# A change to a kernel

A Trainium2 kernel in raw Bass. Each change is traced through the code before it is run; then its result is given, and at the end why.

## The inputs

From the reference program:

~~~python
kernel_name = 'mk_vit_tower_d1_tok_img768_r4_0978e2'
~~~

The reference program's inputs, by name, type and shape:

~~~text
x: float32 [64, 3, 224, 224]
L0_tok_W: float32 [192, 768]
L0_tok_b: float32 [192]
L0_tok_class_token: float32 [1, 192]
L0_tok_pos_embed: float32 [197, 192]
L0_attn_w_qkv: float32 [192, 576]
L0_attn_w_proj: float32 [192, 192]
L0_attn_b_proj: float32 [192]
L0_ffn_router_w: float32 [8, 192]
L0_ffn_w1: float32 [8, 192, 768]
L0_ffn_b1: float32 [8, 768]
L0_ffn_w2: float32 [8, 768, 192]
L0_ffn_b2: float32 [8, 192]
~~~

## The kernel

This version passes the check below. Parts that the changes do not touch are left out, as marked.

~~~python
from contextlib import ExitStack
import numpy as np
import concourse.bass as bass
from concourse import mybir
F32 = mybir.dt.float32
F16 = mybir.dt.float16
BF16 = mybir.dt.bfloat16
U16 = mybir.dt.uint16
U32 = mybir.dt.uint32
I32 = mybir.dt.int32
ALU = mybir.AluOpType
ACT = mybir.ActivationFunctionType
# ... lines 13 to 16 left out
D = 192
DIN = CHANS * PATCH * PATCH
KIN = DIN // 128
HEADS, DH = 12, 16
REACH = 6
TOKENS = IMGS * SEQ
WINDOWS, QUERIES, KEYS = 8, 30, 42
TRIO, QUADS = 3, 4
VKEYS, VCOLS = TRIO * KEYS, HEADS * (DH + 1)
SPAN = WINDOWS * QUERIES
ROWS = SPAN // 2
BLOCKS = -(-TOKENS // SPAN)
GROUPS = -(-BLOCKS // 2)
KEY_WIDTH = SPAN + 2 * REACH
H_RING, QK_RING, RING = 6, 3, 4
TAB_PARTS, TAB_ROWS = 110, 440
assert QUERIES + 2 * REACH == KEYS and TRIO * QUADS == HEADS and TAB_ROWS >= SEQ - 1 + SPAN
EXPERTS, FF = 8, 768
MF = FF // 128
WS = 64.0
EPS = 1e-5
MASKED = -1e30
CHOSEN = 2
NUMBER_AT = 2 * D
WEIGHT_AT = NUMBER_AT + 2
PAYLOAD = WEIGHT_AT + 2 * EXPERTS
BATCH = 384
PARTS = BATCH // 128
UPS = 4
REGION = TOKENS + BATCH
SPARE = EXPERTS * REGION
BATCHES = (CHOSEN * TOKENS + EXPERTS * (BATCH - 1)) // BATCH
# ... lines 49 to 60 stand in the diff
PART_AT = (0, 5, 11, COUNTS_READ, STEPS)
STACK = [list(range(128)), list(range(128, 192)) + list(range(64)), list(range(64, 192))]
PRODUCTS = [(0, 0, 0), (1, 1, 0), (2, 2, 0), (0, 0, 1), (1, 1, 1)]
def need(eng, sem, value):
    if not isinstance(value, int) or value > 0:
        eng.wait_ge(sem, value)
# ... lines 67 to 72 left out
def runs(t, behind):
    return behind <= t < BLOCKS + behind
# ... lines 75 to 90 left out
def vit_tower(nc, xt, w_embed, bias_tab, pos, w_qk, w_v, w_p, b_p, router, w1, b1, w2, b2,
# ... lines 92 to 96 left out
    with ExitStack() as ctx:
# ... lines 98 to 111 left out
        base = [sb(f"base{k}", [1, EXPERTS + 1], F32)[:] for k in range(2)]
# ... lines 113 to 137 left out
        region_end = [sb(f"region_end{k}", [128, EXPERTS], F32) for k in range(2)]
# ... lines 139 to 159 left out
        table_space = [stage1[:].rearrange("p a c -> p (a c)")[0:1], after_keys[0:1, PARTS * PAYLOAD // 2:]]
# ... lines 161 to 169 left out
        bias2 = [space[:, xT_cols + at:xT_cols + at + D] for space, at in ((tabs[:], 0), (norm_side[:], 0), (wqk_both[:], 0), (wqk_both[:], D))]
# ... lines 171 to 175 left out
        weight = [sb(f"weight{k}", [128, PARTS], F32) for k in range(4)]
# ... lines 177 to 181 left out
        on = sb("on", [128, 2, D], F32)
# ... lines 183 to 209 left out
        up = [near[:, 0:BATCH], scores[:, 0, 0:BATCH], scores[:, 1, 0:BATCH], token_bank[:, 0:BATCH], far[:, 0:BATCH], mixed[:, 0:BATCH]]
        down = qk[:, 0:PARTS, 0:D]
# ... lines 212 to 222 left out
        s_sent = [sem(f"sent{k}") for k in range(RING)]
        s_rows = [sem(f"rows_in{k}") for k in range(4)]
        s_xT = [sem(f"xT_in{k}") for k in range(4)]
        s_added = [sem(f"added{k}") for k in range(2)]
        SENT, ADDED = 16 * 2 * CHOSEN, 16 * PARTS
        KDMA, VDMA = 16 * HEADS, 16 * TRIO
        def key_halves(h, block):
            chunk, at = (1, DH * h) if h < 8 else (2, 64 + DH * (h - 8))
# ... lines 231 to 237 stand in the diff
        def last(u, back=0):
            return isinstance(u, int) and u >= BATCHES - 1 - back
# ... lines 240 to 243 left out
        def _(sp):
            sp.dma_start(we[:], w_embed).then_inc(s["first_in"], 16)
            for dst, src in ((bias_rows, bias_tab), (pos_rows, pos)):
                sp.dma_start(dst, src).then_inc(s["rows_in"], 16)
            sp.dma_start(patches[0][:], xt[0]).then_inc(s_patch[0], 16)
            for dst, src in ((identf[:], ident),
                             (weights32["wqk"], w_qk), (weights32["wv"], w_v),
                             (weights32["wp"], w_p), (weights32["wr"], router), (above32, above), (token_at[:], token_no)):
                sp.dma_start(dst, src).then_inc(s["load_c"], 16)
            sp.dma_start(region_end[0][:], region_at).then_inc(s["load_c"], 16)
            for dst, src in ((number, numbers), (base[0], base_at)):
                sp.dma_start(dst, src).then_inc(s["numbers_in"], 16)
# ... lines 256 to 270 left out
            sp.dma_start(out[TOKENS:TOKENS + BATCH, :].rearrange("(p r) c -> p (r c)", r=PARTS), zero_rows).then_inc(s["zeros_out"], 16)
            def load(u, k):
                row = sp.value_load(batch_row[0:1, u:u + 1] if isinstance(u, int) else batch_row[0:1, bass.ds(u, 1)], min_val=0, max_val=SPARE)
                sp.dma_start(xT[k], sorted_dram[bass.ds(row, BATCH), 0:NUMBER_AT].bitcast(F16), transpose=True).then_inc(s_xT[k], 16)
                sp.dma_start(rows[k][:], sorted_dram[bass.ds(row, BATCH), NUMBER_AT:PAYLOAD].rearrange("(r p) c -> p r c", r=PARTS))\
                  .then_inc(s_rows[k], 16)
                sp.dma_start(bias2[k], b2[bass.ds(expert_of(sp, u), 1), :, :].rearrange("a p d -> (a p) d")).then_inc(s_rows[k], 16)
            def load_behind(u, k):
                need(sp, s["up_done"], MF * (u - 1))
                need(sp, s["meta_set"], u - 1)
                need(sp, s["biased"], u - 1)
# ... lines 282 to 293 stand in the diff
                    sp.wait_ge(s["qk_lo_set"], min(a + 2, BLOCKS))
                    need(sp, s["scored"], 2 * a)
                    for h in range(8 if a < BLOCKS - 3 else HEADS):
# ... lines 297 to 302 stand in the diff
                    need(sp, s["h1_set"], t - 1)
                    load_tab(t)
                if runs(t, 2):
# ... lines 306 to 311 stand in the diff
                    sp.wait_ge(s["v_out"], 16 * min(a + 2, BLOCKS))
                    need(sp, s["pv_done"], a)
                    for r in range(TRIO):
                        src = bass.AP(v_handle, SPAN * a * VCOLS + r * QUADS * (DH + 1),
                                      [[VCOLS, KEYS], [QUERIES * VCOLS, WINDOWS], [1, QUADS * (DH + 1)]])
                        cols = slice(r * QUADS * (DH + 1), (r + 1) * QUADS * (DH + 1))
# ... lines 318 to 333 stand in the diff
            pipeline(sp, body)
            for u in range(7, WIDE_FROM - 1):
                load_behind(u, u % 4)
            sp.wait_ge(s["fill_in"], 16)
            sp.dma_start(sorted_dram[SPARE:SPARE + BATCH, :].rearrange("(p r) c -> p r c", r=PARTS), fill_rows).then_inc(s["filled"], 16)
            sp.wait_ge(s["end_set"], 1)
            for e in range(EXPERTS):
                at = sp.value_load(end_i[0:1, e:e + 1], min_val=e * REGION, max_val=e * REGION + TOKENS)
# ... lines 342 to 345 left out
            for r in range(RING):
                sp.wait_ge(s_sent[r], SENT * len(range(r, BLOCKS, RING)))
            sp.wait_ge(s["table_step"], TABLE_STEPS)
# ... lines 349 to 355 left out
        def _(pool):
# ... lines 357 to 370 left out
            def add_rows(u, k, p):
                pool.wait_ge(s["y_set"], u + 1)
# ... lines 373 to 376 left out
                pool.tensor_tensor(carrier[:, 1:2], carrier[:, 0:1], carrier[:, 0:1], ALU.mult).then_inc(s["carried"], 1)
                for n in range(PARTS):
                    pool.indirect_dma_start(out=out, out_offset=bass.IndirectOffsetOnAxis(ap=token[k][:, n:n + 1], axis=0),
                                            in_=y[k % 2][:, n, :], in_offset=None, compute_op=ALU.add).then_inc(s_added[k % 2], 16)
            def rsqrt(mv, rs, number, n_th):
                pool.wait_ge(s["aggr" + number], n_th)
                pool.tensor_tensor(mv[:, :, 1], mv[:, :, 1], eps[0:ROWS, :], ALU.add).then_inc(s["var" + number], 1)
                pool.wait_ge(s["var" + number], n_th)
                need(pool, s["normed" + number], n_th - 1)
                pool.tensor_tensor(rs[:], mv[:, :, 1], half_pow[0:ROWS, :], ALU.pow).then_inc(s["rstd" + number], 1)
            def scatter(block, n):
                ring, rows = block // 2 % (RING // 2), tile_rows(block, n)
                for j in range(CHOSEN):
                    at = place[ring][0:rows, 2 * (block % 2) + n, j:j + 1]
                    pool.indirect_dma_start(out=sorted_dram, out_offset=bass.IndirectOffsetOnAxis(ap=at, axis=0),
# ... lines 392 to 397 stand in the diff
                    dst = payload[:, at:at + 2, :].bitcast(F16)
                    pool.tensor_tensor(dst[:, :, D:2 * D], xn2[:], dst[:, :, 0:D], ALU.subtract).then_inc(s["lo2"], 1)
                if t > BLOCKS + 1:
                    u = t - BLOCKS - 2
                    if u == 0:
                        pool.wait_ge(s["h2_out"], 16 * EARLY_BLOCKS)
                        pool.wait_ge(s["zeros_out"], 16)
                    add_rows(u, u % 4, u // 4)
                if t >= BLOCKS:
                    if runs(t, 5):
# ... lines 408 to 414 stand in the diff
                    need(pool, s["turned1"], f)
# ... lines 416 to 428 stand in the diff
                add_rows(u, u % 4, u // 4)
            pool.wait_ge(s["h2_out"], 16 * (BLOCKS + 1))
            batch_pipeline(pool, add_rows)
            for k in range(2):
                pool.wait_ge(s_added[k], ADDED * ((BATCHES + 1 - k) // 2))
        @block.scalar
        def _(act):
# ... lines 436 to 439 left out
            for name, w in weights32.items():
                act.mul(weights16[name][0][:], w, WS).then_inc(s["weights"], 1)
            act.wait_ge(s["setup1"], 32)
            for row in (0, 32):
                act.mul(bp[row:row + 1, :], bp32[row:row + 1, :], WS).then_inc(s["weights"], 1)
            def pieces(bank):
                return bank[:].bitcast(F16)[:, 0:6 * ROWS].rearrange("p (n c r) -> p n c r", n=2, c=3)
            def gelu(u, k, m):
                if m == 0:
                    if isinstance(u, int) and u == 0:
                        act.wait_ge(s["table_step"], EARLY_STEPS)
                    act.wait_ge(s["meta_set"], u + 1)
                act.wait_ge(s["up_done"], MF * u + m + 1)
                need(act, s["lo_done"], MF // 2 * (u - 1) + m // 2 + 1)
                act.activation(act_out[:, m, :], bank_of(u, m), ACT.Gelu, bias=bias[k % 2][:, m:m + 1], scale=1.0 / WS).then_inc(s["gelu_done"], 1)
            def body(t):
                f, g, a, c, d, b = t, t - 1, t - 3, t - 4, t - 5, t - 6
                v = t - BLOCKS
                def early(*chunks):
                    for m in chunks:
                        if v >= 0:
                            gelu(v, v % 4, m)
                e, piece = expert_piece(t + 1)
                if piece == 0:
                    if e == 0:
                        act.wait_ge(s["setup2"], 2)
# ... lines 466 to 473 stand in the diff
                    act.wait_ge(s["qk_lo_set"], min(a + 2, BLOCKS))
                    need(act, s["scored"], 2 * a)
                    for h in range(8, HEADS):
                        act.dma_start(*key_halves(h, a)).then_inc(s["k_diag_set"], 16)
                def exponentials():
                    act.wait_ge(s["shifted"], 2 * (c + 1))
                    act.activation(flat, flat, ACT.Exp, scale=DH ** -0.5 / (WS * WS)).then_inc(s["exp_set"], 1)
                def high_routed():
                    act.wait_ge(s["normed2"], b + 1)
                    need(act, s_sent[b % RING], SENT * (b // RING))
                    at = 2 * (b % RING)
                    act.copy(payload[:, at:at + 2, 0:D].bitcast(F16), xn2[:]).then_inc(s["hi2"], 1)
                grp, due = groups(t, 8)
                def second_share():
                    act.wait_ge(s["step"], STEPS * grp + PART_AT[1] + 2)
                    act.activation(ratio[:], second[:], ACT.Exp).then_inc(s["weighed"], 1)
                def features():
                    act.wait_ge(s["turned1"], g + 1)
                    need(act, s["v_done"], g)
                    act.copy(xT1.rearrange("p c (n r) -> p n c r", n=2), pieces(token_bank)).then_inc(s["xT_set"], 1)
                def attended():
                    act.wait_ge(s["o_turned"], d + 1)
                    need(act, s["proj_done"], d)
                    act.copy(oT[:].rearrange("p c (x q) -> p c x q", q=QUERIES),
                             far[:].bitcast(F16)[:, 0:6 * 128].rearrange("p (c x r) -> p c x r", c=3, r=32)[:, :, :, 0:QUERIES]).then_inc(s["oT_set"], 1)
                def routed_features():
                    act.wait_ge(s["turned2"], b + 1)
                    need(act, s["routed"], b)
                    act.copy(xT2[:].rearrange("p n c r -> p (n c r)"), token_bank[:].bitcast(F16)[:, 0:6 * ROWS]).then_inc(s["xT2_set"], 1)
                def probabilities():
                    need(act, s["pv_done"], c)
                    for n in range(2):
                        act.wait_ge(s["prob_turned"], 2 * c + n + 1)
                        act.copy(pT[:, n].rearrange("p m q -> p (m q)"), scores[0:VKEYS, n, :]).then_inc(s["p_set"], 1)
                if v < 0:
                    if runs(t, 4):
                        exponentials()
                    if runs(t, 6):
                        high_routed()
                    if due:
                        second_share()
                    if runs(t, 1):
                        features()
                    if runs(t, 5):
                        attended()
                    if runs(t, 6):
# ... lines 520 to 547 stand in the diff
                if runs(t, 6):
                    act.wait_ge(s["routed"], b + 1)
                    if b % 2 == 0:
                        need(act, s["marks_set"], b // 2)
# ... lines 552 to 559 stand in the diff
                    act.copy(qk16[g % QK_RING][:, :, 0, REACH:REACH + SPAN], qk[:, 0:3, 0:SPAN]).then_inc(s["qk_hi_set"], 1)
                    act.wait_ge(s["v_done"], g + 1)
                    need(act, s["v_out"], 16 * g)
# ... lines 563 to 569 stand in the diff
                    act.copy(xs1[:, :, 0:D], xn1[:]).then_inc(s["hi1"], 1)
                if runs(t, 5):
                    act.wait_ge(s["h2_set"], d + 1)
                    at = SPAN * d
                    if d < BLOCKS - 1:
                        act.dma_start(out[at:at + SPAN, :].rearrange("(n p) c -> p n c", n=2), h2[:]).then_inc(s["h2_out"], 16)
                    else:
                        for n in range(2):
                            rows = tile_rows(d, n)
                            act.dma_start(out[at + ROWS * n:at + ROWS * n + rows, :], h2[0:rows, n, :]).then_inc(s["h2_out"], 16)
                if piece == 0:
                    act.wait_ge(s["staged"], 32 * (e + 1))
                    act.mul(w1s[0][:, e, 0, :], stage1[:, 0, :], WS).then_inc(s["split_hi"], 1)
                if piece == 1:
                    act.mul(w1s[0][:, e, 1:3, :], stage1[:, 1:3, :], WS).then_inc(s["split_hi"], 1)
                if piece == 2:
                    act.mul(w2s[0][:, e], stage2[:], WS).then_inc(s["split_hi"], 1)
# ... lines 587 to 601 left out
        def _(dve):
            dve.wait_ge(s["rows_in"], 32)
            dve.tensor_tensor(bias_rows, bias_rows, pos_rows, ALU.add).then_inc(s["tab_set"], 1)
# ... lines 605 to 621 left out
            def route_steps(grp, part):
                gk, ring, tiles = grp % 2, grp % (RING // 2), 2 * min(2, BLOCKS - 2 * grp)
                count = [PART_AT[part]]
                def then(ins):
                    count[0] += 1
                    ins.then_inc(s["step"], 1)
                    dve.wait_ge(s["step"], STEPS * grp + count[0])
# ... lines 629 to 638 left out
                if part == 1:
# ... lines 640 to 644 left out
                    dve.tensor_tensor(marks[:], chosen[0][:], chosen[1][:], ALU.add).then_inc(s["marks_set"], 1)
# ... lines 646 to 650 left out
                if part == 3:
# ... lines 652 to 659 left out
                    for j, share in enumerate((best, ratio)):
                        then(dve.scalar_tensor_tensor(out=scaled[j][:], in0=chosen[j][:], scalar=1.0, in1=over_experts(share),
                                                      op0=ALU.mult, op1=ALU.mult))
                    mine = payload[:, 4 * ring:4 * ring + tiles, :]
                    then(dve.tensor_tensor(mine[:, :, WEIGHT_AT:PAYLOAD].bitcast(F32), scaled[0][:, 0:tiles], scaled[1][:, 0:tiles], ALU.add))
                    then(dve.tensor_scalar(mine[:, :, NUMBER_AT:WEIGHT_AT].bitcast(U32).rearrange("p n c -> p (n c)"), token_at[:, 0:tiles], 0.0, None, ALU.add))
                    then(dve.tensor_scalar(token_at[:], token_at[:], 2.0 * SPAN, None, ALU.add))
                assert count[0] == PART_AT[part + 1], count[0]
            steps = [0]
            def then(ins):
# ... lines 670 to 682 stand in the diff
                then(dve.tensor_scalar(count_i, count_i, float(THIRD_UP), None, ALU.mult))
                then(dve.tensor_scalar(count_i, count_i, THIRD_SHIFT, None, ALU.logical_shift_right))
# ... lines 685 to 690 stand in the diff
                then(dve.tensor_tensor(step_up, first[:, 1:], first[:, 0:EXPERTS + 1], ALU.subtract))
                each = number[:, 0:slots]
                then(dve.tensor_tensor(begun, each.unsqueeze(2).to_broadcast(MAP), begins.unsqueeze(1).to_broadcast(MAP), ALU.is_ge))
                then(dve.tensor_reduce(total, begun[:, :, 1:EXPERTS], AX.X, ALU.add))
                then(dve.tensor_scalar(batch_expert[:, first_slot:first_slot + slots], total, 0.0, None, ALU.add))
                then(dve.tensor_tensor(begun, begun, step_up.unsqueeze(1).to_broadcast(MAP), ALU.mult))
                then(dve.tensor_reduce(total, begun, AX.X, ALU.add))
# ... lines 698 to 706 stand in the diff
                then(dve.memset(taken[:, EXPERTS:], 0.0))
                then(dve.scalar_tensor_tensor(out=base[1], in0=taken, scalar=float(BATCH), in1=base[0], op0=ALU.mult, op1=ALU.add))
                assert steps[0] == EARLY_STEPS, steps[0]
            def meta(u, k, p):
                e = expert_of(dve, u)
                dve.wait_ge(s_rows[k], 32 * (p + 1))
                need(dve, s["gelu_done"], MF * (u - 1))
                dve.tensor_scalar(bias[k % 2][:], b1s[:, bass.ds(e, 1), :].rearrange("p a m -> p (a m)"), 0.0, None, ALU.add)
                dve.tensor_scalar(weight[k][:], rows[k][:, :, WEIGHT_AT - NUMBER_AT:].bitcast(F32)[:, :, bass.ds(e, 1)].rearrange("p n a -> p (n a)"),
                                  0.0, None, ALU.add)
                dve.tensor_copy(token[k][:], rows[k][:, :, 0:WEIGHT_AT - NUMBER_AT].bitcast(U32).rearrange("p n a -> p (n a)"))\
                   .then_inc(s["meta_set"], 1)
            def split(u, k, j):
                m = slice(2 * j, 2 * j + 2)
                dve.wait_ge(s["gelu_done"], MF * u + 2 * j + 2)
                need(dve, s["down_done"], u - 1)
# ... lines 723 to 746 stand in the diff
                if v == 0:
                    dve.wait_ge(s["b1_in"], 16)
                    meta(0, 0, 0)
                if due:
                    route_steps(grp, 1)
                if v >= 0:
                    split(v, v % 4, 0)
                if runs(t, 0):
                    dve.wait_ge(s["embedded"], f + 1)
                    dve.wait_ge(s_tab[f % 2], nth_load(f))
                    dve.tensor_tensor(h1[f % H_RING][:], near[0:ROWS, 0:2 * D].rearrange("p (n c) -> p n c", n=2), tab[f % 2][:],
                                      ALU.add).then_inc(s["h1_set"], 1)
                    dve.wait_ge(s["h1_set"], f + 1)
# ... lines 760 to 762 left out
                if t == 0:
# ... lines 764 to 769 left out
                    dve.scalar_tensor_tensor(out=bp[32:33, :], in0=bp32[32:33, :], scalar=WS, in1=bp[32:33, :],
                                             op0=ALU.mult, op1=ALU.subtract).then_inc(s["setup2"], 1)
                if due:
                    route_steps(grp, 2)
                    route_steps(grp, 3)
                    if grp == GROUPS - 1:
# ... lines 776 to 781 stand in the diff
                if e is not None:
                    dve.wait_ge(s["split_hi"], PIECES * e + piece + 1)
                    if piece == 2:
                        ins = dve.scalar_tensor_tensor(out=w2s[1][:, e], in0=stage2[:], scalar=WS, in1=w2s[0][:, e], op0=ALU.mult, op1=ALU.subtract)
                    else:
                        ins = dve.scalar_tensor_tensor(out=w1s[1][:, e, piece, :], in0=stage1[:, piece, :], scalar=WS, in1=w1s[0][:, e, piece, :],
                                                       op0=ALU.mult, op1=ALU.subtract)
# ... lines 789 to 803 left out
                if runs(t, 5):
                    dve.wait_ge(s["proj_done"], d + 1)
                    need(dve, s["h2_out"], 16 * d)
                    dve.scalar_tensor_tensor(out=h2[:].rearrange("p n c -> p (n c)"), in0=far[0:ROWS, 0:2 * D], scalar=1.0 / WS,
# ... lines 808 to 815 stand in the diff
                    dve.reciprocal(rden[:], o[:, :, :, DH]).then_inc(s["den_set"], 1)
                    dve.wait_ge(s["den_set"], c + 1)
# ... lines 818 to 830 stand in the diff
                        dve.tensor_reduce(mx[:, n], scores[:, n, 0:HEADS * KEYS].rearrange("p (h c) -> p h c", c=KEYS), AX.X, ALU.max)\
                           .then_inc(s["max_set"], 1)
                    need(dve, s["prob_turned"], 2 * a)
                    for n in range(2):
# ... lines 835 to 840 stand in the diff
                    split(u + 1, (u + 1) % 4, j)
                finish(u, u % 4, u // 4)
            def late(u, k, p):
                if not last(u):
                    for j in range(MF // 2):
                        split(u + 1, k + 1, j)
                finish(u, k, p)
            batch_pipeline(dve, late)
        @block.tensor
        def _(pe):
            def turn(src, dst, place):
                rows = src.shape[0]
                for n in range(2):
                    for c in range(3):
                        at = place(n, c)
                        ins = pe.transpose(dst[:, at:at + rows], src[:, n, 128 * c:128 * c + 128], ident16[0:rows, 0:rows])
                return ins
            def up_chunk(u, k, p, e, m):
                if m == 0:
                    pe.wait_ge(s_xT[k], 16 * (p + 1))
                if not isinstance(u, int) or u > WIDE_FROM:
# ... lines 862 to 873 stand in the diff
                    pe.wait_ge(s["logit_set"], BLOCKS)
                    pe.wait_ge(s["h2_set"], BLOCKS)
                elif m == 5:
                    pe.wait_ge(s["norm_done"], BLOCKS)
                    pe.wait_ge(s["step"], STEPS * (GROUPS - 1) + COUNTS_READ)
                for j, (c, w, h) in enumerate(PRODUCTS):
                    ins = pe.matmul(bank_of(u, m), w1s[h][:, bass.ds(e, 1), w, 128 * m:128 * m + 128].rearrange("p a c -> p (a c)"),
                                    xT[k][:, c, :], start=(j == 0), stop=(j == len(PRODUCTS) - 1))
# ... lines 882 to 889 stand in the diff
                    high, low = (w2s[h][:, bass.ds(e, 1), m, :].rearrange("p a d -> p (a d)") for h in range(2))
                    pe.matmul(down[:, n, :], g_hi[k % 2][:, m, cols], high, start=(m == 0), stop=False)
                    pe.matmul(down[:, n, :], g_hi[k % 2][:, m, cols], low, start=False, stop=False)
                    ins = pe.matmul(down[:, n, :], g_lo[k % 2][:, m, cols], high, start=False, stop=(m == MF - 1))
                if i == 5:
                    ins.then_inc(s["down_done"], 1)
            def body(t):
                f, g, a, c, d, b = t, t - 1, t - 3, t - 4, t - 5, t - 6
                v = t - BLOCKS
                if v == 0:
                    pe.wait_ge(s["table_step"], EARLY_STEPS)
# ... lines 901 to 904 left out
                def early(*chunks):
                    for m in chunks:
                        if v >= 0:
                            up_chunk(v, v % 4, v // 4, of_up, m)
                        if v > 0:
                            if v == 1 and m == 0:
                                pe.wait_ge(s["qk_main"], BLOCKS)
                            down_part(v - 1, (v - 1) % 4, of_down, m)
# ... lines 913 to 922 left out
                if runs(t, 0):
                    pe.wait_ge(s_patch[f % 2], nth_load(f))
                    need(pe, s["h1_set"], f)
# ... lines 926 to 933 stand in the diff
                    turn(xs1, token_bank[:].bitcast(F16), lambda n, c: (3 * n + c) * ROWS).then_inc(s["turned1"], 1)
                if runs(t, 5):
# ... lines 936 to 943 stand in the diff
                        for m in range(QUADS):
                            ins = pe.transpose(scores[0:VKEYS, n, 128 * m:128 * m + 128],
# ... lines 946 to 952 stand in the diff
                    tiles = 2 * min(2, BLOCKS - 2 * grp)
# ... lines 954 to 969 left out
                if runs(t, 1):
                    pe.wait_ge(s["xT_set"], g + 1)
                    need(pe, s["qk_main"], g)
                    for j in range(3):
                        for i, (x, w, half) in enumerate(PRODUCTS):
# ... lines 975 to 981 stand in the diff
                        pe.wait_ge(s["oT_set"], d + 1)
# ... lines 983 to 989 left out
                if runs(t, 1):
                    for n in range(2):
                        for j, (x, w, half) in enumerate(PRODUCTS):
# ... lines 993 to 999 stand in the diff
                        pe.wait_ge(s["logit_set"], b + 1)
                    for n in range(2):
                        dst = far[0:ROWS, n * D:n * D + D]
                        pe.matmul(dst, ones16[:, 0:ROWS], bp[:], start=True, stop=False)
# ... lines 1004 to 1010 stand in the diff
                    need(pe, s["norm_done"], c)
                    if counted:
                        pe.wait_ge(s["step"], STEPS * grp + COUNTS_READ)
                    for n in range(2):
                        for m in range(QUADS):
                            for w in range(4):
                                at = n * VCOLS + m * TRIO * (DH + 1)
                                values = v_diag[:, 4 * n + w, :].rearrange("p (r m e) -> p r m e", r=TRIO, m=QUADS)[:, :, m, :]
# ... lines 1019 to 1026 stand in the diff
                    for n in range(2):
                        pe.matmul(scores[:, n, 0:HEADS * KEYS].rearrange("p (h c) -> p h c", c=KEYS), identb[:],
                                  band16[a % 2][:, n, :].bitcast(BF16).unsqueeze(1).to_broadcast([128, HEADS, KEYS]), start=True, stop=False)
                    for n in range(2):
                        for j, (of_q, of_k) in enumerate(((0, 0), (1, 0), (0, 1))):
                            for chunk, heads in ((0, slice(0, 8)), (2, slice(8, HEADS))):
                                for w in range(4):
                                    at = QUERIES * (4 * n + w)
                                    dst = scores[32 * w:32 * w + 32, n, heads.start * KEYS:heads.stop * KEYS]
# ... lines 1036 to 1052 left out
            pe.wait_ge(s["table_step"], TABLE_STEPS)
# ... lines 1054 to 1123 left out
~~~

## The check

Each version is built for the chip and then run in the instruction-level simulator with its race detector on. The run must end, and the outputs must be finite and agree with the reference within bounds. A version can fail by a data race, a semaphore race, a deadlock, NaN or inf, wrong values, a read of memory that it has not written, or a refusal by the build. The simulator fills memory that was never written with NaN and refuses most reads of bytes that still belong to an earlier tile.

## Change 1, to the kernel above

~~~diff
--- before.py
+++ after.py
@@ -49,12 +49,12 @@
 HEAD = 11
 EARLY_GROUP, EARLY_AT = 20, 51
 EARLY_BLOCKS = 2 * (EARLY_GROUP + 1)
-WIDE_FROM = 9
+TWO_FROM, WIDE_FROM = 4, 9
 LATE = BATCHES - HEAD
 EARLY_STEPS, TABLE_STEPS = 23, 42
 assert (BATCHES - 2 - HEAD) % 4 == 0 and WIDE_FROM + 2 == HEAD
 assert CHOSEN * EARLY_BLOCKS * SPAN - EXPERTS * (BATCH - 1) > (HEAD - 1) * BATCH
-assert 2 * EARLY_GROUP + 8 < EARLY_AT < 2 * (EARLY_GROUP + 2) + 8
+assert 2 * EARLY_GROUP + 8 < EARLY_AT - 2 < 2 * (EARLY_GROUP + 2) + 8
 THIRD_UP, THIRD_SHIFT = 171, 9
 assert PARTS == 3 and all(n * THIRD_UP >> THIRD_SHIFT == n // 3 for n in range((TOKENS + BATCH) // 128 + 1))
 STEPS, COUNTS_READ = 26, 13
@@ -231,7 +231,9 @@
             to = DH * (h % 8)
             return k_diag[to:to + DH, h], qk16[block % QK_RING][at:at + DH, chunk]
         def bank_of(u, m):
-            return up[m if not isinstance(u, int) or u >= WIDE_FROM else 0]
+            if isinstance(u, int) and u < WIDE_FROM:
+                return up[m % 2 if u >= TWO_FROM else 0]
+            return up[m]
         def expert_of(eng, u):
             at = batch_expert[0:1, u:u + 1] if isinstance(u, int) else batch_expert[0:1, bass.ds(u, 1)]
             return eng.value_load(at, min_val=0, max_val=EXPERTS - 1)
@@ -282,12 +284,6 @@
                 load(u + 2, (k + 2) % 4)
             def body(t):
                 g, a = t - 2, t - 4
-                if t == BLOCKS + 1:
-                    sp.wait_ge(s["table_step"], EARLY_STEPS)
-                    for r in range(RING):
-                        sp.wait_ge(s_sent[r], SENT * len(range(r, EARLY_BLOCKS, RING)))
-                    sp.wait_ge(s["h1_set"], BLOCKS)
-                    load(0, 0)
                 if runs(t, 4):
                     if a == 0:
                         sp.wait_ge(s["zeros_out"], 16)
@@ -297,6 +293,12 @@
                         sp.dma_start(*key_halves(h, a)).then_inc(s["k_diag_set"], 16)
                 if runs(t, 3):
                     load_band(t - 3)
+                if t == BLOCKS:
+                    sp.wait_ge(s["table_step"], EARLY_STEPS)
+                    for r in range(RING):
+                        sp.wait_ge(s_sent[r], SENT * len(range(r, EARLY_BLOCKS, RING)))
+                    sp.wait_ge(s["h1_set"], BLOCKS)
+                    load(0, 0)
                 if runs(t, 0) and t > 0:
                     need(sp, s["embedded"], t - 1)
                     sp.dma_start(patches[t % 2][:], xt[t]).then_inc(s_patch[t % 2], 16)
@@ -306,6 +308,17 @@
                     sp.wait_ge(s["v_set"], g + 1)
                     sp.dma_start(v_dram[REACH + SPAN * g:REACH + SPAN * g + SPAN, :].rearrange("(n p) c -> p n c", n=2),
                                  v_rows[:].rearrange("p n h d -> p n (h d)")).then_inc(s["v_out"], 16)
+                if t == BLOCKS + 1:
+                    sp.wait_ge(s["turned1"], BLOCKS)
+                    load(1, 1)
+                if t > BLOCKS + 1:
+                    u = t - BLOCKS - 2
+                    if u == 0:
+                        sp.wait_ge(s["qk_done"], BLOCKS)
+                    if u == 1:
+                        sp.wait_ge(s["v_done"], BLOCKS)
+                        sp.wait_ge(s["v_out"], 16 * BLOCKS)
+                    load_behind(u, u % 4)
                 if runs(t, 4):
                     if a == 0:
                         sp.wait_ge(s["pad_set"], 32)
@@ -318,16 +331,6 @@
                         sp.dma_start(v_diag[r * KEYS:(r + 1) * KEYS, :, cols], src).then_inc(s["v_in"], 16)
                 if t == 6:
                     sp.dma_start(b1s[:], b1).then_inc(s["b1_in"], 16)
-                if t == BLOCKS + 1:
-                    sp.wait_ge(s["turned1"], BLOCKS)
-                    load(1, 1)
-                if t > BLOCKS + 1:
-                    u = t - BLOCKS - 2
-                    if u == 0:
-                        sp.wait_ge(s["qk_done"], BLOCKS)
-                    if u == 1:
-                        sp.wait_ge(s["v_done"], BLOCKS)
-                    load_behind(u, u % 4)
                 if t == BLOCKS + 4:
                     sp.wait_ge(s["scored"], 2 * BLOCKS)
                     sp.dma_start(fill_rows, fill).then_inc(s["fill_in"], 16)
@@ -392,6 +395,8 @@
                                             in_=payload[0:rows, 2 * (block % RING) + n, :], in_offset=None).then_inc(s_sent[block % RING], 16)
             def body(t):
                 f, c, d, b = t, t - 4, t - 5, t - 6
+                if t > BLOCKS and runs(t, 9):
+                    scatter(t - 9, 1)
                 if runs(t, 6):
                     pool.wait_ge(s["hi2"], b + 1)
                     at = 2 * (b % RING)
@@ -408,7 +413,7 @@
                         rsqrt(mv2, rs2, "2", d + 1)
                 if runs(t, 0):
                     rsqrt(mv1, rs1, "1", f + 1)
-                if runs(t, 9):
+                if t <= BLOCKS and runs(t, 9):
                     scatter(t - 9, 1)
                 if runs(t, 0):
                     pool.wait_ge(s["hi1"], f + 1)
@@ -416,13 +421,12 @@
                     pool.tensor_tensor(xs1[:, :, D:], xn1[:], xs1[:, :, 0:D], ALU.subtract).then_inc(s["lo1"], 1)
                 if t < BLOCKS and runs(t, 5):
                     rsqrt(mv2, rs2, "2", d + 1)
-                if runs(t, 8):
-                    pool.wait_ge(s["step"], STEPS * ((t - 8) // 2 + 1))
                 if runs(t, 4):
                     pool.wait_ge(s["o_hi_set"], c + 1)
                     need(pool, s["o_turned"], c)
                     pool.tensor_tensor(os_[:, :, D:], on[:], os_[:, :, 0:D], ALU.subtract).then_inc(s["o_lo_set"], 1)
                 if runs(t, 8):
+                    pool.wait_ge(s["step"], STEPS * ((t - 8) // 2 + 1))
                     scatter(t - 8, 0)
             pipeline(pool, body)
             for u in range(7, HEAD):
@@ -466,8 +470,7 @@
                     need(act, s["split_lo"], PIECES * e)
                     act.dma_start(stage1[:], w1[e]).then_inc(s["staged"], 16)
                     act.dma_start(stage2[:], w2[e]).then_inc(s["staged"], 16)
-                if v > 0:
-                    early(0)
+                early(0)
                 if runs(t, 3) and a < BLOCKS - 3:
                     if a == 0:
                         act.wait_ge(s["zeros_out"], 16)
@@ -520,28 +523,21 @@
                         routed_features()
                     if runs(t, 4):
                         probabilities()
-                elif v == 0:
-                    features()
-                    attended()
-                    exponentials()
-                    high_routed()
-                    early(0)
-                    probabilities()
-                    routed_features()
-                    early(1)
                 else:
+                    if runs(t, 1):
+                        features()
                     if runs(t, 5):
                         attended()
                     early(1)
                     if runs(t, 4):
                         exponentials()
+                    if due:
+                        second_share()
                     if runs(t, 6):
                         high_routed()
                     early(2)
                     if runs(t, 4):
                         probabilities()
-                    if due:
-                        second_share()
                     if runs(t, 6):
                         routed_features()
                     early(3)
@@ -552,8 +548,6 @@
                     at = 2 * (b % 2)
                     act.mul(logit[:, at:at + 2, :], far[0:ROWS, 0:2 * EXPERTS].rearrange("p (n e) -> p n e", n=2), 1.0 / WS)\
                        .then_inc(s["logit_set"], 1)
-                if v == 0:
-                    early(2)
                 if runs(t, 1):
                     act.wait_ge(s["qk_done"], g + 1)
                     need(act, s["scored"], 2 * (g - 2))
@@ -563,7 +557,7 @@
                     if t == 1:
                         act.wait_ge(s["zero_mem"], 2)
                     act.copy(v_rows[:, :, :, 0:DH], token_bank[0:ROWS, 0:2 * D].rearrange("p (n x e) -> p n x e", n=2, e=DH)).then_inc(s["v_set"], 1)
-                early(*((3, 4, 5) if v == 0 else (4, 5)))
+                early(4, 5)
                 if runs(t, 0):
                     act.wait_ge(s["normed1"], f + 1)
                     need(act, s["turned1"], f)
@@ -670,13 +664,14 @@
                 steps[0] += 1
                 ins.then_inc(s["table_step"], 1)
                 dve.wait_ge(s["table_step"], steps[0])
-            def list_batches(space, ends, rounding, starts, first_slot, slots):
-                MAP = [1, slots, EXPERTS + 1]
-                sizes = [MAP[1] * MAP[2], slots] + [2 * EXPERTS] * 4 + [EXPERTS + 2] * 2 + [EXPERTS] * 2
+            def table_parts(space, slots):
+                sizes = [slots * (EXPERTS + 1), slots] + [2 * EXPERTS] * 4 + [EXPERTS + 2] * 2 + [EXPERTS] * 2
                 at = [sum(sizes[:n]) for n in range(len(sizes) + 1)]
-                begun, total, *prefix, spare, first, count, count_i = (space[:, i:j] for i, j in zip(at, at[1:]))
-                begun, count_i = begun.rearrange("p (b e) -> p b e", e=EXPERTS + 1), count_i.bitcast(I32)
-                then(dve.memset(space[:, at[2]:at[8]], 0.0))
+                return [space[:, i:j] for i, j in zip(at, at[1:])], space[:, at[2]:at[8]]
+            def count_batches(space, ends, rounding, starts, slots):
+                (_, _, *prefix, _, _, count, count_i), cleared = table_parts(space, slots)
+                count_i = count_i.bitcast(I32)
+                then(dve.memset(cleared, 0.0))
                 then(dve.tensor_tensor(count, ends, starts[:, 0:EXPERTS], ALU.subtract))
                 then(dve.tensor_scalar(count_i, count, float(rounding), None, ALU.add))
                 then(dve.tensor_scalar(count_i, count_i, 7, None, ALU.logical_shift_right))
@@ -685,6 +680,10 @@
                 then(dve.tensor_copy(prefix[0][:, EXPERTS:], count_i))
                 for n in range(3):
                     then(dve.tensor_tensor(prefix[n + 1][:, EXPERTS:], prefix[n][:, EXPERTS:], prefix[n][:, EXPERTS - 2 ** n:2 * EXPERTS - 2 ** n], ALU.add))
+            def list_batches(space, starts, first_slot, slots):
+                MAP = [1, slots, EXPERTS + 1]
+                (begun, total, *prefix, spare, first, _, _), _ = table_parts(space, slots)
+                begun = begun.rearrange("p (b e) -> p b e", e=EXPERTS + 1)
                 begins = prefix[3][:, EXPERTS - 1:]
                 then(dve.scalar_tensor_tensor(out=first[:, 1:], in0=begins, scalar=-float(BATCH), in1=starts, op0=ALU.mult, op1=ALU.add))
                 step_up = spare[:, 0:EXPERTS + 1]
@@ -698,9 +697,11 @@
                 then(dve.scalar_tensor_tensor(out=total, in0=each, scalar=float(BATCH), in1=total, op0=ALU.mult, op1=ALU.add))
                 then(dve.tensor_scalar(batch_row[:, first_slot:first_slot + slots], total, float(SPARE), None, ALU.min))
                 return begins, prefix[0][:, EXPERTS:], spare
+            def count_early():
+                dve.wait_ge(s["numbers_in"], 32)
+                count_batches(table_space[0], region_end[(EARLY_GROUP + 1) % 2][0:1, :], 0, base[0], HEAD)
             def list_early():
-                dve.wait_ge(s["numbers_in"], 32)
-                begins, full, taken = list_batches(table_space[0], region_end[(EARLY_GROUP + 1) % 2][0:1, :], 0, base[0], 0, HEAD)
+                begins, full, taken = list_batches(table_space[0], base[0], 0, HEAD)
                 taken = taken[:, 0:EXPERTS + 1]
                 then(dve.tensor_scalar(taken[:, 0:EXPERTS], begins[:, 0:EXPERTS], -1.0, float(HEAD), ALU.mult, ALU.add))
                 then(dve.scalar_tensor_tensor(out=taken[:, 0:EXPERTS], in0=taken[:, 0:EXPERTS], scalar=0.0, in1=full, op0=ALU.max, op1=ALU.min))
@@ -723,24 +724,28 @@
                 dve.tensor_copy(g_hi[k % 2][:, m, :], act_out[:, m, :]).then_inc(s["hi_done"], 1)
                 dve.wait_ge(s["hi_done"], MF // 2 * u + j + 1)
                 dve.tensor_tensor(g_lo[k % 2][:, m, :], act_out[:, m, :], g_hi[k % 2][:, m, :], ALU.subtract).then_inc(s["lo_done"], 1)
+            WIDE = [128, PARTS, D]
+            def add_bias(u, k):
+                dve.wait_ge(s["down_done"], u + 1)
+                dve.scalar_tensor_tensor(out=y[k % 2], in0=down, scalar=1.0 / WS, in1=bias2[k].unsqueeze(1).to_broadcast(WIDE), op0=ALU.mult, op1=ALU.add)\
+                   .then_inc(s["biased"], 1)
+            def weigh(u, k):
+                dve.wait_ge(s["biased"], u + 1)
+                dve.tensor_tensor(y[k % 2], y[k % 2], weight[k][:].unsqueeze(2).to_broadcast(WIDE), ALU.mult).then_inc(s["y_set"], 1)
             def finish(u, k, p):
                 need(dve, s_added[k % 2], ADDED * (2 * p + k // 2))
                 if not last(u, 1):
                     meta(u + 2, (k + 2) % 4, p + (k + 2) // 4)
-                dve.wait_ge(s["down_done"], u + 1)
-                wide = [128, PARTS, D]
-                dst = y[k % 2]
-                dve.scalar_tensor_tensor(out=dst, in0=down, scalar=1.0 / WS, in1=bias2[k].unsqueeze(1).to_broadcast(wide), op0=ALU.mult, op1=ALU.add)\
-                   .then_inc(s["biased"], 1)
-                dve.wait_ge(s["biased"], u + 1)
-                dve.tensor_tensor(dst, dst, weight[k][:].unsqueeze(2).to_broadcast(wide), ALU.mult).then_inc(s["y_set"], 1)
+                add_bias(u, k)
+                weigh(u, k)
             def body(t):
                 f, g, a, c, d, b = t, t - 1, t - 3, t - 4, t - 5, t - 6
                 grp_0, due_0 = groups(t, 7)
                 grp, due = groups(t, 8)
                 v = t - BLOCKS
                 if t == BLOCKS + 8:
-                    list_batches(table_space[1], region_end[GROUPS % 2][0:1, :], BATCH - 1, base[1], HEAD, LATE)
+                    count_batches(table_space[1], region_end[GROUPS % 2][0:1, :], BATCH - 1, base[1], LATE)
+                    list_batches(table_space[1], base[1], HEAD, LATE)
                     assert steps[0] == TABLE_STEPS, steps[0]
                 if runs(t, 6):
                     normalise(h2, mv2, rs2, xn2, "2", b + 1)
@@ -776,6 +781,8 @@
                         dve.tensor_copy(end_i, region_end[GROUPS % 2][0:1, :]).then_inc(s["end_set"], 1)
                 if v >= 0:
                     split(v, v % 4, 1)
+                if t == EARLY_AT - 2:
+                    count_early()
                 if t == EARLY_AT:
                     list_early()
                 e, piece = expert_piece(t)
@@ -808,8 +815,12 @@
                                              in1=h1[d % H_RING][:].rearrange("p n c -> p (n c)"), op0=ALU.mult, op1=ALU.add).then_inc(s["h2_set"], 1)
                     dve.wait_ge(s["h2_set"], d + 1)
                     statistics(h2, st2, mv2, "2", d + 1)
-                if v >= 0:
-                    split(v, v % 4, 2)
+                if v > 0:
+                    if v == 2:
+                        dve.wait_ge(s["v_out"], 16 * BLOCKS)
+                        dve.wait_ge(s["v_done"], BLOCKS)
+                    need(dve, s_added[(v - 1) % 2], ADDED * ((v - 1) // 2))
+                    add_bias(v - 1, (v - 1) % 4)
                 if runs(t, 4):
                     dve.wait_ge(s["pv_done"], c + 1)
                     o = mixed[:, 0:2 * VCOLS].rearrange("p (n h e) -> p n h e", n=2, h=HEADS)
@@ -818,13 +829,9 @@
                     need(dve, s["o_lo_set"], c)
                     dve.tensor_tensor(on[:].rearrange("p n (h e) -> p n h e", h=HEADS), o[:, :, :, 0:DH],
                                       rden[:].unsqueeze(3).to_broadcast([128, 2, HEADS, DH]), ALU.mult).then_inc(s["norm_done"], 1)
-                if v == 0:
-                    meta(1, 1, 0)
-                if v > 0:
-                    if v == 2:
-                        dve.wait_ge(s["v_out"], 16 * BLOCKS)
-                        dve.wait_ge(s["v_done"], BLOCKS)
-                    finish(v - 1, (v - 1) % 4, (v - 1) // 4)
+                if v >= 0:
+                    split(v, v % 4, 2)
+                    meta(v + 1, (v + 1) % 4, (v + 1) // 4)
                 if runs(t, 3):
                     for n in range(2):
                         dve.wait_ge(s["scored"], 2 * a + n + 1)
@@ -835,6 +842,8 @@
                         dve.wait_ge(s["max_set"], 2 * a + n + 1)
                         dve.tensor_tensor(prob[:, n], scores[:, n, 0:HEADS * KEYS].rearrange("p (h c) -> p h c", c=KEYS),
                                           mx[:, n].unsqueeze(2).to_broadcast([128, HEADS, KEYS]), ALU.subtract).then_inc(s["shifted"], 1)
+                if v > 0:
+                    weigh(v - 1, (v - 1) % 4)
             pipeline(dve, body)
             for u in range(WIDE_FROM - 1, HEAD):
                 for j in range(MF // 2):
@@ -862,12 +871,14 @@
                     pe.wait_ge(s["gelu_done"], MF * (u - 1) + m + 1)
                 elif u == 0 and m == 0:
                     pe.wait_ge(s["h1_set"], BLOCKS)
+                elif u < TWO_FROM or (u, m) == (TWO_FROM, 0):
+                    pe.wait_ge(s["gelu_done"], MF * u + m)
                 elif u < WIDE_FROM:
-                    pe.wait_ge(s["gelu_done"], MF * u + m)
+                    if (u, m) == (TWO_FROM, 1):
+                        pe.wait_ge(s["p_set"], 2 * BLOCKS)
+                    pe.wait_ge(s["gelu_done"], MF * u + m - 1)
                 elif m == 0:
                     pe.wait_ge(s["gelu_done"], MF * u)
-                elif m == 1:
-                    pe.wait_ge(s["p_set"], 2 * BLOCKS)
                 elif m == 3:
                     pe.wait_ge(s["xT2_set"], BLOCKS)
                 elif m == 4:
@@ -882,8 +893,10 @@
                 ins.then_inc(s["up_done"], 1)
             def down_part(u, k, e, i):
                 if i == 0:
+                    pe.wait_ge(s["lo_done"], MF // 2 * u + 2)
+                    need(pe, s["biased"], u)
+                if i == 1:
                     pe.wait_ge(s["lo_done"], MF // 2 * (u + 1))
-                    need(pe, s["biased"], u)
                 n = i // 2
                 cols = slice(128 * n, 128 * n + 128)
                 for m in range(3 * (i % 2), 3 * (i % 2) + 3):
@@ -926,8 +939,7 @@
                     embed(0)
                     embed(1).then_inc(s["embedded"], 1)
                 grp, counted = groups(t, 8)
-                if v > 0:
-                    early(0)
+                early(0)
                 if runs(t, 1):
                     pe.wait_ge(s["lo1"], g + 1)
                     need(pe, s["v_set"], g)
@@ -936,8 +948,9 @@
                     pe.wait_ge(s["o_lo_set"], d + 1)
                     need(pe, s["h2_set"], d)
                     turn(os_, far[:].bitcast(F16), lambda n, c: (2 * c + n) * 128).then_inc(s["o_turned"], 1)
+                early(1)
                 if v > 0:
-                    early(1, 2)
+                    early(2)
                 if runs(t, 4):
                     pe.wait_ge(s["exp_set"], c + 1)
                     for n in range(2):
@@ -946,7 +959,7 @@
                                                prob[:, n, TRIO * m:TRIO * m + TRIO, :].rearrange("p h c -> p (h c)"), identf[:])
                         ins.then_inc(s["prob_turned"], 1)
                 if v == 0:
-                    early(0)
+                    early(2)
                 if counted:
                     pe.wait_ge(s["marks_set"], grp + 1)
                     pe.wait_ge(s["norm_done"], min(c, BLOCKS))
@@ -975,7 +988,7 @@
                             ins = pe.matmul(qk[:, j, 0:SPAN], wqk[half][:, w, 128 * j:128 * j + 128], xT1[:, x, :],
                                             start=(i == 0), stop=(i == len(PRODUCTS) - 1))
                     ins.then_inc(s["qk_done"], 1)
-                early(1 if v == 0 else 3)
+                early(3)
                 if runs(t, 6):
                     pe.wait_ge(s["xT2_set"], b + 1)
                     if runs(t, 5):
@@ -993,7 +1006,7 @@
                             ins = pe.matmul(token_bank[0:ROWS, n * D:n * D + D], xT1[:, x, n * ROWS:n * ROWS + ROWS], wv[half][:, w, :],
                                             start=(j == 0), stop=(j == len(PRODUCTS) - 1))
                     ins.then_inc(s["v_done"], 1)
-                early(*((2, 3) if v == 0 else (4,)))
+                early(4)
                 if runs(t, 5):
                     pe.wait_ge(s["oT_set"], d + 1)
                     if runs(t, 6):
@@ -1004,7 +1017,7 @@
                         for j, (x, w, half) in enumerate(PRODUCTS):
                             ins = pe.matmul(dst, oT[:, x, n * ROWS:n * ROWS + ROWS], wp[half][:, w, :], start=False, stop=(j == len(PRODUCTS) - 1))
                     ins.then_inc(s["proj_done"], 1)
-                early(4 if v == 0 else 5)
+                early(5)
                 if runs(t, 4):
                     pe.wait_ge(s["p_set"], 2 * (c + 1))
                     pe.wait_ge(s["v_in"], VDMA * (c + 1))
@@ -1019,8 +1032,6 @@
                                 ins = pe.matmul(mixed[32 * w:32 * w + 32, at:at + TRIO * (DH + 1)].rearrange("p (r e) -> p r e", r=TRIO),
                                                 pT[:, n, m, 32 * w:32 * w + 32], values, start=True, stop=True)
                     ins.then_inc(s["pv_done"], 1)
-                if v == 0:
-                    early(5)
                 if runs(t, 3):
                     pe.wait_ge(s["k_diag_set"], KDMA * (a + 1))
                     pe.wait_ge(s_band[a % 2], nth_load(a))
~~~

### Trace

1. Hunks in order.
 - Constants: `TWO_FROM`, and an assert using `EARLY_AT - 2`.
 - `bank_of`: PSUM banks `near` and `scores[:,0]` for batches 4 to 8.
 - SP: `load(0,0)` moves to t == BLOCKS; `load(1,1)` and `load_behind` move ahead of the `v_diag` loads; a `v_out` wait is added.
 - Pool: `scatter(t-9,1)` moves up for t > BLOCKS; the `step` wait moves below the `os_` subtract.
 - ACT: the v == 0 branch merges into the general one; `second_share` moves.
 - DVE: `list_batches` splits into count and list; `finish` splits into `add_bias` and `weigh`; `split(v,2)` and `meta(v+1)` move.
 - PE: up-bank waits, `down_part` waits, and the places of `early`.

2. Two up banks. Batch 4 m=0 waits gelu_done 24, so `near` is free. Its m=1 waits p_set 2·BLOCKS and then gelu_done 24. Is `scores[:,0]` free by then? The last probabilities (c = BLOCKS-1) are copied at t = BLOCKS+3, and p_set counts that copy, so it is. m=2 waits 25: chunk 0 has left `near`. m=3 waits 26: chunk 1 has left `scores`. Batch 5 m=0 waits 29, so batch 4 chunk 4 is read; m=1 waits 30, so chunk 5 is read. Batch 8 follows the same pattern. Batch 9 m=0 waits 54, which frees both banks, so dropping the p_set wait at its m=1 loses nothing: PE waited on it at (4,1). PE and ACT always use different banks here, as the Trainium skill's PSUM page demands for engines running at once. Closed.

3. `down_part`. i=0 handles n=0, m=0..2 after lo_done 3u+2. Splits 0 and 1 cover m=0..3, so that is enough. i=1 takes m=3..5 after lo_done 3(u+1). lo_done follows hi_done within each split, so `g_hi` is ready too. `biased` ≥ u still guards `down` at i=0. The qk bank handover at v=1 keeps its qk_main wait. Closed.

4. Table split. The unpackings give ten parts with four prefixes in both callers. The memset still covers prefixes, spare and first. Steps: count has 1+1+1+1+1+1+1+3 = 10; list has first, step_up, ge, reduce, expert, mult, reduce, multiply-add, min = 9; the early tail has 4. 10+9+4 = 23 = EARLY_STEPS, and 23+19 = 42 = TABLE_STEPS. `region_end[1]` is written by group 20 at t=48, read at 49, and group 22 writes it at 52. `list_early` no longer reads it.

5. Could `stage1`, which holds the table, be overwritten between t=49 and t=51? The last expert piece is fixed by `expert_piece`, whose lines are left out. The printed code shows no weight load after 49, but does not settle it either way; this stays a small risk.

6. SP at t = BLOCKS. `load(0,0)` waits table_step 23 (DVE t=51; the passing code's `meta(0)` precedes `list_early` in a body, so BLOCKS > 51), the 42 blocks' scatters (issued by t=50) and h1_set BLOCKS (t = BLOCKS-1). None needs a later step. Could a later block's scatter satisfy an s_sent wait? `high_routed` holds block b until SENT·(b//RING), so block 42 on ring 2 follows the completion of block 38. Closed.

7. SP at BLOCKS+1 issues `load(1,1)` after turned1 BLOCKS and after v_set BLOCKS. DVE waits for it in `meta(1)` at the end of v=0. turned1 comes early in PE v=0; v_set comes from ACT v=0 before `early(4, 5)`, and needs v_done, which PE raises after `early(3)`. No cycle. At BLOCKS+2 `load(2)` waits qk_done; at BLOCKS+3 `load(3)` waits v_done and v_out, the latter a wait that the earlier `v_diag` position used to supply. At BLOCKS+4 `load(4)` needs up_done 6, meta_set 1, biased 1; all come from v ≤ 1, while its reader `meta(4)` sits in DVE v=3.

8. v=0 walked across engines. PE `early(0)` needs xT 0 and h1_set. ACT `gelu(0)` needs meta_set 1, raised by DVE after `normalise`. PE then turns `xs1` and `os_` from step t-1 data, and `early(1)` needs gelu_done 1. ACT does features, attended, `gelu(1)`; DVE `split(0,0)` gets 2. PE probability transposes need exp_set, which ACT raises after `gelu(1)`; `early(2)` needs 2. ACT `gelu(2)`, probabilities, routed_features, `gelu(3)` follow PE's turns. PE `early(4)` needs 4; `early(5)` needs 5, supplied after the logit, qk and v copies, whose producers PE issued before. No cycle.

9. Does the earlier `gelu(0)` write `act_out` over something live? It waits table_step 23 and, through up_done, h1_set BLOCKS. The allocation of `act_out` is left out. Nothing printed shows a live owner.

10. v ≥ 1. DVE `add_bias(v-1)` waits down_done v, which PE raises at `early(5)`, before `pv_done` of that step. What PE needs first is marks_set and h2 inputs, all earlier in DVE's body, and `gelu(4)` at the latest from ACT. ACT's `second_share` needs only part 1's second step; DVE `split(v,0)` after it needs `gelu(1)`, which precedes `second_share`. ACT's h2_set wait is met before `add_bias`. No cycle.

11. Buffer reuse. `add_bias(v-1)` waits s_added[(v-1)%2] ≥ ADDED·((v-1)//2), equal to the old 2p + k//2. At v=3 this is batch 0's adds, issued by Pool at v=2. That same wait precedes `meta(v+1)`, whose token slot was batch v-3's. v=8 metas 9, then the post-loop `finish(8)` metas 10: each once. `weigh` reads slot v-1, distinct from v+1. `y[1]` at v=2 keeps the v_out and v_done waits.

12. Pool. `scatter(t-9,1)` at the top relies on the step wait of its previous body: block t-9 needs STEPS·((t-9)//2+1), exactly that value. `add_rows(v-2)` needs y_set v-1, raised at the end of DVE v-1; that body needs from Pool only items of its own or earlier bodies. At v == 0 `second_share` appears only if `due`, which the earlier v == 0 branch shows not to occur there.

13. Forecast. No certain fault appears. The riskiest new access is PE's write to `scores[:,0]` at batch 4, closed by `pe.wait_ge(s["p_set"], 2 * BLOCKS)`. Left over are the unseen aliases and the stage timing of step 5. A pass is expected.

Verdict before the run: it passes the check (chance of passing: 80 in 100).

### Result

The version passed the check. It also gave the right result on a Trainium2 chip.

## Why change 1 passed

A near version failed with a data race:

~~~text
RaceCondition: Single-core race (core 0)
WRITE(token2) without proper synchronization with prior op READ(token2) that updates added0 to 160, but this WRITE only waited on added0 >= 144.
Prior Instruction I-3785 :  PL DMACopy out=[dt.float32@out_0_set:[[192, 12992], [1, 192]]] in=[dt.float32@both_patches_set+2304:[[2880, 128], [1, 192]], dt.uint32@token2_set:[[3, 128], [1, 1]], R[Pool_last_index_3783]] queue=qPoolDynamic mode=Copy oob_is_err=True cce_op=AluOpType.add single_packet=False ant_dge_precooked=False  update:S[added0]+=16
Current Instruction I-11399 : DVE TensorCopy out=[dt.uint32@token2_set:[[3, 128], [1, 3]]] in=[dt.uint32@rows2_set:[[27, 128], [9, 3]]]  update:S[meta_set]++1
~~~

From that version to this one:

~~~diff
--- before.py
+++ after.py
@@ -726,6 +726,5 @@
                 dve.tensor_tensor(g_lo[k % 2][:, m, :], act_out[:, m, :], g_hi[k % 2][:, m, :], ALU.subtract).then_inc(s["lo_done"], 1)
             WIDE = [128, PARTS, D]
-            def add_bias(u, k, p):
-                need(dve, s_added[k % 2], ADDED * (2 * p + k // 2))
+            def add_bias(u, k):
                 dve.wait_ge(s["down_done"], u + 1)
                 dve.scalar_tensor_tensor(out=y[k % 2], in0=down, scalar=1.0 / WS, in1=bias2[k].unsqueeze(1).to_broadcast(WIDE), op0=ALU.mult, op1=ALU.add)\
@@ -735,7 +734,8 @@
                 dve.tensor_tensor(y[k % 2], y[k % 2], weight[k][:].unsqueeze(2).to_broadcast(WIDE), ALU.mult).then_inc(s["y_set"], 1)
             def finish(u, k, p):
+                need(dve, s_added[k % 2], ADDED * (2 * p + k // 2))
                 if not last(u, 1):
                     meta(u + 2, (k + 2) % 4, p + (k + 2) // 4)
-                add_bias(u, k, p)
+                add_bias(u, k)
                 weigh(u, k)
             def body(t):
@@ -820,5 +820,6 @@
                         dve.wait_ge(s["v_out"], 16 * BLOCKS)
                         dve.wait_ge(s["v_done"], BLOCKS)
-                    add_bias(v - 1, (v - 1) % 4, (v - 1) // 4)
+                    need(dve, s_added[(v - 1) % 2], ADDED * ((v - 1) // 2))
+                    add_bias(v - 1, (v - 1) % 4)
                 if runs(t, 4):
                     dve.wait_ge(s["pv_done"], c + 1)
~~~

The easiest place to break was the reuse of the token slots once `finish` was split. `meta(u + 2, ...)` overwrites the slot of batch u-2, whose indices Pool's `indirect_dma_start` still reads.

Here ADDED = 16·3 = 48. The first trip after the body loop is `finish(8, 0, 2)`. It runs `need(dve, s_added[k % 2], ADDED * (2 * p + k // 2))`, which is 192 on added0, so batches 0, 2, 4 and 6 have landed before `meta(10)` writes token2.

The near version had this `need` inside `add_bias`, which `finish` called after `meta`. DVE's latest wait on added0 was then `add_bias(6)` at v = 7, 48·3 = 144. Batch 6's first add takes added0 from 144 to 160 and reads token2. The message names that pair: the READ updating added0 to 160, and the DVE TensorCopy into token2 that waited only for 144.

Inside the body the same `need` stands before `add_bias(v - 1)`, ahead of `meta(v + 1)`, whose slot held batch v-3. At v = 7 the wait of 144 covers batch 4, the old user of slot 0.

The deciding rule is in the code and the message: a slot's writer must be ordered after the slot's last DMA reader, here by a wait for the count that includes it.

The trace in hindsight. Step 11 decided it: "That same wait precedes `meta(v+1)`" is right inside the body. For the trip after the loop, though, it says only "`finish(8)` metas 10: each once" and never tests the 192 wait before that `meta`, the spot where the near version raced.

The recounts hold: 10 + 9 + 4 = 23 and 23 + 19 = 42, the waits 24, 25, 26, 29, 30 and 54, and load(4)'s 6, 1, 1.

Steps 5 and 9 rested on left-out lines (`expert_piece`, the place of `act_out`). The pass settles both doubts for the simulator, and the right chip result agrees with it.

To carry over. When a function holding a slot wait is split, check at every call site, the trip after the loop included, that the wait still stands before the first write to any slot it guards, and recount its value for that slot's last DMA reader.
